# A change to a kernel

A Trainium2 kernel in Tile for eight cores. Each change is traced through the code before it is run; then its result is given, and at the end why.

## The inputs

From the reference program:

~~~python
kernel_name = 'mk_conv_preact_d2_conv_nchw256_7c378b'
~~~

The reference program's inputs, by name, type and shape, before any split over the cores:

~~~text
x: bfloat16 [2, 256, 64, 64]
L0_conv_gamma: bfloat16 [256]
L0_conv_beta: bfloat16 [256]
L0_conv_W_in: bfloat16 [1024, 256]
L0_conv_conv_w: bfloat16 [512, 1, 4]
L0_conv_conv_b: bfloat16 [512]
L0_conv_W_xp: bfloat16 [48, 512]
L0_conv_W_dt: bfloat16 [512, 16]
L0_conv_b_dt: bfloat16 [512]
L0_conv_A_log: bfloat16 [512, 16]
L0_conv_D: bfloat16 [512]
L0_conv_W_out: bfloat16 [256, 512]
L0_conv_W1: bfloat16 [1024, 256]
L0_conv_b1: bfloat16 [1024]
L0_conv_W2: bfloat16 [256, 1024]
L0_conv_b2: bfloat16 [256]
L1_conv_qkv_w: bfloat16 [768, 256]
L1_conv_qkv_b: bfloat16 [768]
~~~

## The kernel

This version passes the check below. Parts that the changes do not touch are left out, as marked.

~~~python
from concourse import mybir
import concourse.bass as bass
F32 = mybir.dt.float32
BF = mybir.dt.bfloat16
ALU = mybir.AluOpType
AF = mybir.ActivationFunctionType
AX = mybir.AxisListType
G8 = [list(range(8))]
SC = 32 ** -0.5
ENGS = (mybir.EngineType.PE, mybir.EngineType.Activation, mybir.EngineType.DVE)
ET = mybir.EngineType
THR = (50.0 * 32 ** 0.5) ** 2
LNEXP = "natural_log_exp_and_others"
def input_shard_spec():
    return {"L0_conv_A_log": (("core_a", "core_b", "hbm"), None)}
def kernel(tc, ins, outs):
    nc = tc.nc
    out = outs[0]
    x = ins["x"].rearrange("b c h w -> b c (h w)")
    W = {k[8:]: v for k, v in ins.items() if k != "x"}
    psp = nc.sync.partition_id()
    pdve = nc.vector.partition_id()
    from contextlib import ExitStack
    es = ExitStack()
    with es:
        cp = es.enter_context(tc.sbuf_pool(name="const", bufs=1))
        wk = es.enter_context(tc.sbuf_pool(name="work", bufs=1))
        dp = es.enter_context(tc.tile_pool(name="dram", bufs=2, space=bass.MemoryType.DRAM))
        misc = es.enter_context(tc.psum_pool(name="misc", bufs=2))
        yps = es.enter_context(tc.psum_pool(name="yps", bufs=1))
        sps = es.enter_context(tc.psum_pool(name="sps", bufs=2))
        pvp = es.enter_context(tc.psum_pool(name="pvp", bufs=1))
        def mp():
            return misc.tile([128, 512], F32, name="mp", tag="mp")
        def bc(ap, shape):
            return ap.to_broadcast(shape)
        xs = [cp.tile([128, 2, 4, 131], BF, name=f"xs{b}") for b in range(2)]
        with nc.allow_non_contiguous_dma(reason="small"):
            def xload(b):
                xb = x[b].rearrange("(ct p) t -> p ct t", p=128)
                nc.sync.dma_start(out=xs[b][:, :, 0, 3:131], in_=xb[:, :, bass.ds(psp * 128, 128)])
                nc.sync.dma_start(out=xs[b][:, :, 0, 0:3], in_=xb[:, :, bass.ds((psp * 128 + 4093) % 4096, 3)])
                for s in range(1, 4):
                    nc.sync.dma_start(out=xs[b][:, :, s, :], in_=xb[:, :, bass.ds(psp * 128 + (1024 * s - 3), 131)])
            xload(0)
            win_n = wk.tile([128, 4, 256], BF, name="win_n", tag="dtb", bufs=4)
            nc.scalar.dma_start(out=win_n[:], in_=W["W_in"][0:512].rearrange("(p b) c -> p b c", b=4))
            cw_n = cp.tile([128, 4, 4], BF, name="cw_n")
            nc.scalar.dma_start(out=cw_n[:], in_=W["conv_w"].rearrange("(p b) o k -> p b (o k)", b=4))
            wz_n = wk.tile([128, 4, 256], BF, name="wz_n", tag="dtb", bufs=4)
            nc.scalar.dma_start(out=wz_n[:], in_=W["W_in"][512:1024].rearrange("(p b) c -> p b c", b=4))
            wxp_n = wk.tile([48, 512], BF, name="wxp_n", tag="xy")
            nc.scalar.dma_start(out=wxp_n[:], in_=W["W_xp"][:, :])
            xload(1)
            wdt_n = cp.tile([128, 4, 16], BF, name="wdt_n")
            nc.sync.dma_start(out=wdt_n[:], in_=W["W_dt"].rearrange("(p b) r -> p b r", b=4))
            al16 = wk.tile([16, 8, 8], BF, name="al16", tag="y2", bufs=2)
            nc.sync.dma_start(out=al16[:], in_=W["A_log"].rearrange("(a b) (h n) -> a (b h) n", b=4, n=8))
            vecs = cp.tile([128, 3, 4], BF, name="vecs")
            for j, nm in enumerate(("conv_b", "b_dt", "D")):
                nc.sync.dma_start(out=vecs[:, j, :], in_=W[nm].rearrange("(p b) -> p b", b=4))
            gb = cp.tile([128, 3, 2], BF, name="gb")
            for j, nm in enumerate(("gamma", "beta", "b2")):
                nc.sync.dma_start(out=gb[:, j, :], in_=W[nm].rearrange("(ct p) -> p ct", p=128))
            wo_n = cp.tile([128, 2, 512], BF, name="wo_n", tag="qr0")
            w12_n = cp.tile([128, 2, 2048], BF, name="w12_n", tag="kr0")
            w1_n = w12_n[:, 0].rearrange("p (m c) -> p m c", c=256)
            w2_n = w12_n[:, 1].rearrange("p (k h) -> p k h", k=2)
            b1row = cp.tile([1, 1024], BF, name="b1row")
            nc.sync.dma_start(out=b1row[:], in_=W["b1"].rearrange("(o h) -> o h", o=1))
            wq_n = cp.tile([96, 256], BF, name="wq_n")
            nc.sync.dma_start(out=wq_n[:], in_=W["qkv_w"].rearrange("(z h) c -> z h c", z=3)[:, bass.ds(psp * 32, 32), :])
            bq_n = cp.tile([1, 3, 32], BF, name="bq_n")
            nc.sync.dma_start(out=bq_n[:], in_=W["qkv_b"].rearrange("(o z h) -> o z h", o=1, z=3)[:, :, bass.ds(psp * 32, 32)])
        ident = cp.tile([128, 128], BF, name="ident")
        nc.gpsimd.memset(ident[:], 1.0)
        nc.gpsimd.affine_select(out=ident[:], in_=ident[:], compare_op=ALU.is_equal, fill=0.0, base=0, pattern=[[-1, 128]], channel_multiplier=1)
        ones256 = cp.tile([128, 128], BF, name="ones256")
        nc.gpsimd.memset(ones256[:], 1.0 / 256.0)
        eps = cp.tile([128, 1], F32, name="eps")
        nc.gpsimd.memset(eps[:], 1e-5)
        gmat = cp.tile([128, 16, 8], F32, name="gmat")
# ... lines 83 to 85 left out
        mk = cp.tile([128, 8], F32, name="mk")
        nc.gpsimd.memset(mk[:], 1.0)
        nc.gpsimd.memset(mk[:, 0:1], 0.0)
        onerow = cp.tile([1, 128], BF, name="onerow")
        nc.gpsimd.memset(onerow[:], 1.0)
        hsel = cp.tile([128, 2], BF, name="hsel")
# ... lines 92 to 94 left out
        m16 = cp.tile([128, 8], F32, name="m16")
# ... lines 96 to 98 left out
        rep16 = cp.tile([16, 8, 16], BF, name="rep16")
        nc.gpsimd.tensor_copy(rep16[:], ident[0:16, 0:16].unsqueeze(1).to_broadcast([16, 8, 16]))
        sel2 = cp.tile([128, 2], F32, name="sel2")
# ... lines 102 to 104 left out
        sel = cp.tile([128, 4, 64], BF, name="sel")
        nc.gpsimd.memset(sel[:], 0.0)
        i2 = wk.tile([128, 2, 256], BF, name="i2", tag="hid")
        nc.gpsimd.memset(i2[:], 0.0)
        for ct in range(2):
            nc.gpsimd.tensor_copy(i2[:, ct, 128 * ct:128 * ct + 128], ident[:])
        brow = cp.tile([1, 3, 128], BF, name="brow")
# ... lines 112 to 114 left out
        wqt = cp.tile([128, 2, 3, 128], BF, name="wqt")
# ... lines 116 to 118 left out
        cwf = cp.tile([128, 16], F32, name="cwf")
        nc.vector.tensor_copy(cwf[:], cw_n[:].rearrange("p b k -> p (b k)"))
        diag = wk.tile([128, 16, 128], BF, name="diag", tag="h", bufs=3)
        for j in range(16):
            nc.vector.tensor_scalar(diag[:, j, :], ident[:], cwf[:, j:j + 1], None, ALU.mult)
        st = cp.tile([128, 4, 2], F32, name="st")
        stf = cp.tile([128, 4, 2], F32, name="stf")
        sta = wk.tile([128, 8, 8], F32, name="sta", tag="ym")
        for b in range(2):
            for ct in range(2):
                b6 = wk.tile([128, 6], F32, name="b6", tag="b6", bufs=4)
# ... lines 130 to 133 left out
        nc.vector.tensor_add(stf[:, :, 1], stf[:, :, 1], st[:, :, 1])
        with tc.collective(replica_groups=G8, shared_outs=[sta[:]], sems=1) as cc:
            inc = cc.remote_dma_broadcast_einops(sta[:], stf[:].rearrange("p a b -> p (a b)"), remote_sem=cc.sems[0], repeat="R p f -> S p R f")
            cc.wait_inc(cc.sems[0], inc, acquire=[sta[:]])
        seln = cp.tile([128, 16], F32, name="seln")
        nc.vector.tensor_reduce(seln[:], ident[:].rearrange("p (n a) -> p a n", a=16), axis=AX.X, op=ALU.add)
        wtap = cp.tile([128, 2, 4, 512], BF, name="wtap", tag="wtap")
        wzT = cp.tile([128, 2, 4, 128], BF, name="wzT")
        wxT = cp.tile([128, 4, 48], BF, name="wxT")
        wBC = cp.tile([128, 4, 32, 16], BF, name="wBC")
        wdT = cp.tile([16, 4, 128], BF, name="wdT")
        for b4 in range(4):
            ps = sps.tile([128, 1024], F32, name="sp", tag="sp")
# ... lines 147 to 150 left out
        for b4 in range(4):
            nc.gpsimd.tensor_copy(sel[:, b4, 16 * b4:16 * b4 + 16], seln[:])
        vf = cp.tile([128, 3, 4], F32, name="vf")
        nc.vector.tensor_copy(vf[:], vecs[:])
        gbf = cp.tile([128, 3, 2], F32, name="gbf")
        nc.vector.tensor_copy(gbf[:], gb[:])
        def gn(avg, k, nm):
            v = cp.tile([128, k], F32, name=nm + "v")
            r = cp.tile([128, k], F32, name=nm + "r")
            nmr = cp.tile([128, k], F32, name=nm + "n")
            m = avg[:, :, 0]
            nc.vector.tensor_mul(v[:], m, m)
            nc.vector.tensor_sub(v[:], avg[:, :, 1], v[:])
            nc.scalar.activation(v[:], v[:], AF.Ln, bias=eps[:])
            nc.scalar.activation(r[:], v[:], AF.Exp, scale=-0.5)
            nc.vector.scalar_tensor_tensor(nmr[:], m, -1.0, r[:], ALU.mult, ALU.mult)
            return r, nmr
        sred = cp.tile([128, 8], F32, name="sred")
        nc.vector.tensor_reduce(sred[:], sta[:].rearrange("p r f -> p f r"), axis=AX.X, op=ALU.add)
        ps = mp()
        nc.tensor.matmul(ps[:, 0:8], gmat[:].rearrange("p g e -> p (g e)"), sred[:], start=True, stop=True)
        avg1 = cp.tile([128, 4, 2], F32, name="avg1")
        nc.vector.tensor_scalar(avg1[:].rearrange("p a b -> p (a b)"), ps[:, 0:8], 0.125, None, ALU.mult)
        r1, nmr1 = gn(avg1, 4, "g1")
        def w_rest():
            ps = mp()
            psv = ps[:, 0:192].rearrange("p (b o) -> p b o", b=4)
            wxv = wxp_n[:].rearrange("o (p b) -> o b p", b=4)
            for b4 in range(4):
                nc.tensor.matmul(psv[:, b4, :], wxv[:, b4, :], ident[0:48, 0:48], start=True, stop=True)
            nc.scalar.copy(wxT[:], psv)
            nc.gpsimd.tensor_copy(wBC[:], wxT[:, :, 16:48].unsqueeze(3).to_broadcast([128, 4, 32, 16]))
            ps = mp()
            for b4 in range(4):
                nc.tensor.matmul(ps[0:16, b4 * 128:b4 * 128 + 128], wdt_n[:, b4, :], ident[:], start=True, stop=True)
            nc.scalar.copy(wdT[:].rearrange("r b p -> r (b p)"), ps[0:16, :])
        def w_z():
            for ct in range(2):
                ps = mp()
                for b4 in range(4):
                    nc.tensor.matmul(ps[:, b4 * 128:b4 * 128 + 128], wz_n[:, b4, ct * 128:ct * 128 + 128], ident[:], start=True, stop=True)
                nc.scalar.copy(wzT[:, ct].rearrange("p b q -> p (b q)"), ps[:])
        st_b = [dict() for _ in range(2)]
        def ln_a(b):
# ... lines 195 to 197 left out
            xg = wk.tile([128, 2, 524], BF, name="xg", tag="da", bufs=4)
            sq = wk.tile([128, 2, 524], BF, name="sq", tag="da", bufs=4)
            for ct in range(2):
                xf = xs[b][:, ct].rearrange("p s i -> p (s i)")
                k = 2 * b + ct
                nc.vector.tensor_scalar(xg[:, ct, :], xf, r1[:, k:k + 1], nmr1[:, k:k + 1], ALU.mult, ALU.add)
                nc.scalar.activation(sq[:, ct, :], xf, AF.Square, bias=nmr1[:, k:k + 1], scale=r1[:, k:k + 1])
            d["xg"], d["sq"] = xg, sq
            d["yn"] = cp.tile([128, 2, 4, 131], BF, name=f"yn{b}", tag="yn0" if b == 0 else "vt1")
        def ln_m(b, h):
            d = st_b[b]
            xg, sq = d["xg"], d["sq"]
            sl = slice(262 * h, 262 * h + 262)
            pp = sps.tile([128, 1024], F32, name="sp", tag="sp")
            pm, pe = pp[:, 0:262], pp[:, 512:774]
            for ct in range(2):
                nc.tensor.matmul(pm, ones256[:], xg[:, ct, sl], start=ct == 0, stop=ct == 1)
            for ct in range(2):
                nc.tensor.matmul(pe, ones256[:], sq[:, ct, sl], start=ct == 0, stop=ct == 1)
            d["lm", h] = pm, pe
        def ln_b(b, h):
# ... lines 219 to 222 left out
            va = wk.tile([128, 262], F32, name="va", tag="pe", bufs=4)
            rs = wk.tile([128, 262], F32, name="rs", tag="pe", bufs=4)
            xc = wk.tile([128, 2, 262], F32, name="xc", tag="h", bufs=3)
# ... lines 226 to 228 left out
            nc.vector.tensor_sub(va[:], pe, va[:])
            nc.scalar.activation(va[:], va[:], AF.Ln, bias=eps[:])
            nc.scalar.activation(rs[:], va[:], AF.Exp, scale=-0.5)
            d["ln", h] = xc, rs
        def ln_c(b, h):
            d = st_b[b]
            xc, rs = d["ln", h]
            sl = slice(262 * h, 262 * h + 262)
            yn = d["yn"]
            ynf = yn[:].rearrange("p c s i -> p c (s i)")
            nc.vector.tensor_mul(xc[:], xc[:], rs[:].unsqueeze(1).to_broadcast([128, 2, 262]))
            for ct in range(2):
                nc.vector.tensor_scalar(ynf[:, ct, sl], xc[:, ct], gbf[:, 0, ct:ct + 1], gbf[:, 1, ct:ct + 1], ALU.mult, ALU.add)
            if h == 0:
                nc.vector.tensor_scalar(yn[:, :, 0, 0:3], yn[:, :, 0, 0:3], mk[:, bass.ds(pdve, 1)], None, ALU.mult)
        def uz(b):
            d = st_b[b]
            if b == 0:
                d["u"] = cp.tile([128, 4, 4, 128], BF, name="u0")[:]
                d["sz"] = cp.tile([128, 4, 4, 128], BF, name="sz0")[:]
            else:
                t = cp.tile([128, 2, 4, 4, 128], BF, name="uz1", tag="kr1")
                d["u"], d["sz"] = t[:, 0], t[:, 1]
        def conv(b, pr, s0=0, n_s=4):
            d = st_b[b]
            yn, u = d["yn"], d["u"]
            w = 128 * n_s
            ps = sps.tile([128, 1024], F32, name="sp", tag="sp")
            for b2 in range(2):
                b4 = 2 * pr + b2
                pv = ps[:, 512 * b2:512 * b2 + w].rearrange("p (s i) -> p s i", s=n_s)
                n = 0
                for ct in range(2):
                    for k in range(4):
                        nc.tensor.matmul(pv, wtap[:, ct, b4, k * 128:k * 128 + 128], yn[:, ct, s0:s0 + n_s, k:k + 128], start=n == 0, stop=n == 7)
                        n += 1
            for b2 in range(2):
                b4 = 2 * pr + b2
                pv = ps[:, 512 * b2:512 * b2 + w].rearrange("p (s i) -> p s i", s=n_s)
                nc.scalar.activation(u[:, b4, s0:s0 + n_s], pv, AF.Silu, bias=vf[:, 0, b4:b4 + 1])
        def zgate(b, pr):
            d = st_b[b]
            yn, sz = d["yn"], d["sz"]
            ps = sps.tile([128, 1024], F32, name="sp", tag="sp")
            for b2 in range(2):
                b4 = 2 * pr + b2
                pv = ps[:, 512 * b2:512 * b2 + 512].rearrange("p (s i) -> p s i", s=4)
                for ct in range(2):
                    nc.tensor.matmul(pv, wzT[:, ct, b4, :], yn[:, ct, :, 3:131], start=ct == 0, stop=ct == 1)
            nc.scalar.activation(sz[:, 2 * pr:2 * pr + 2].rearrange("p b s i -> p (b s i)"), ps[:], AF.Silu)
        def pre_alloc(b):
            d = st_b[b]
            d["dd"] = wk.tile([128, 4, 8, 128], BF, name="dd", tag="dd")
            d["bct"] = wk.tile([128, 4, 4, 128], BF, name="bct", tag="bct")
            d["carry"] = cp.tile([128, 4, 2], BF, name=f"carry{b}")
        def xproj(b, s0=0, n_s=4):
            d = st_b[b]
            u, w = d["u"], 128 * n_s
            ps = mp()
            for b4 in range(4):
                nc.tensor.matmul(ps[0:16, 0:w], wxT[:, b4, 0:16], u[:, b4, s0:s0 + n_s].rearrange("p s i -> p (s i)"), start=b4 == 0, stop=b4 == 3)
            pdt = wk.tile([16, 512], BF, name="pdt", tag="t1")
            nc.vector.tensor_copy(pdt[:, 0:w], ps[0:16, 0:w])
            d["pdt"] = pdt
        def dtg(b, pr, s0=0, n_s=4):
            d = st_b[b]
            dd, pdt, u, w = d["dd"], d["pdt"], d["u"], 128 * n_s
            for b2 in range(2):
                b4 = 2 * pr + b2
                pv = mp()[:, 0:w]
                nc.tensor.matmul(pv, wdT[:, b4, :], pdt[:, 0:w], start=True, stop=True)
                nc.scalar.activation(dd[:, s0:s0 + n_s, 2 * b4, :], pv.rearrange("p (s i) -> p s i", s=n_s), AF.Softplus, bias=vf[:, 1, b4:b4 + 1])
        def dtm(b, s0=0, n_s=4):
            d = st_b[b]
            dd, u = d["dd"], d["u"]
            for b4 in range(4):
                nc.vector.tensor_mul(dd[:, s0:s0 + n_s, 2 * b4 + 1, :], dd[:, s0:s0 + n_s, 2 * b4, :], u[:, b4, s0:s0 + n_s])
        def bcg(b, j, eng, s0=0, n_s=4):
            d = st_b[b]
            u, bct, w = d["u"], d["bct"], 128 * n_s
            ps = mp()
            for b4 in range(4):
                nc.tensor.matmul(ps[:, 0:w], wBC[:, b4, 8 * j:8 * j + 8, :].rearrange("p n a -> p (n a)"), u[:, b4, s0:s0 + n_s].rearrange("p s i -> p (s i)"), start=b4 == 0, stop=b4 == 3)
            pv = ps[:, 0:w].rearrange("p (s i) -> p s i", s=n_s)
            if eng == "v":
                nc.vector.tensor_copy(bct[:, s0:s0 + n_s, j, :], pv)
            else:
                nc.scalar.copy(bct[:, s0:s0 + n_s, j, :], pv)
        def finish_pre(b):
            d = st_b[b]
            for b4 in range(4):
                nc.vector.tensor_scalar(d["u"][:, b4], d["u"][:, b4], vf[:, 2, b4:b4 + 1], None, ALU.mult)
            d["xa"] = cp.tile([128, 4, 8, 132], F32, name=f"xa{b}", tag="xa")
        def exch(b, s):
            d = st_b[b]
            dtx = dp.tile([16, 8, 8, 128], BF, name="dtx", tag="dtx", bufs=2)
            bcr = wk.tile([128, 8, 4, 128], BF, name="bcr", tag="bcr", bufs=2)
            with tc.collective(replica_groups=G8, shared_outs=[dtx[:], bcr[:]], sems=2, stream=f"b{b}") as cc:
                i2_ = cc.remote_dma_broadcast_einops(bcr[:], d["bct"][:, s].rearrange("p c i -> p (c i)"), remote_sem=cc.sems[1], repeat="R p f -> S p R f", strict_dest=False)
                cc.wait_inc(cc.sems[1], i2_, acquire=[bcr[:]])
                i1 = cc.remote_dma_broadcast_einops(dtx[:], d["dd"][:, s], remote_sem=cc.sems[0], rearrange="R (S a) j i -> S a j R i")
                cc.wait_inc(cc.sems[0], i1, acquire=[dtx[:]])
            for b4 in range(4):
                t = wk.tile([128, 2, 1024], BF, name="dtb", tag="dtb", bufs=4)
                nc.sync.dma_start(out=t[:].rearrange("p j t -> p (j t)"), in_=dtx[:, 2 * b4:2 * b4 + 2].rearrange("a j r i -> a (j r i)").unsqueeze(0).to_broadcast([8, 16, 2048]))
                d["dtb", 4 * s + b4] = t
            d["bcr", s] = bcr
        def A(b, k, nh):
            d = st_b[b]
            da = wk.tile([128, 1024], F32, name="da", tag="da", bufs=4)
            nc.scalar.activation(da[:], d["dtb", k][:, 0, :], AF.Exp, scale=aneg[:, 2 * (k % 4) + nh:2 * (k % 4) + nh + 1])
            d["da", k, nh] = da
        def Bm(b, k, pool=False):
            d = st_b[b]
            h = wk.tile([128, 2, 1024], BF, name="h", tag="h", bufs=3)
            bcr, dtb = d["bcr", k // 4], d["dtb", k]
            if pool:
                for nh in range(2):
                    e = nc.gpsimd if nh else nc.vector
                    e.tensor_mul(h[:, nh].rearrange("p (r i) -> p r i", r=8), dtb[:, 1, :].rearrange("p (r i) -> p r i", r=8), bcr[:, :, nh, :])
            else:
                nc.vector.tensor_mul(h[:].rearrange("p h (r i) -> p h r i", r=8),
                                     dtb[:, 1, :].rearrange("p (r i) -> p r i", r=8).unsqueeze(1).to_broadcast([128, 2, 8, 128]),
                                     bcr[:, :, 0:2, :].rearrange("p r h i -> p h r i"))
            d["h", k] = h
            d["hc", k] = wk.tile([128, 2, 1024], BF, name="hc", tag="hc", bufs=2)
        def Sc(b, k, nh, last=False):
            d = st_b[b]
            s, b4 = k // 4, k % 4
            h, hc = d["h", k], d["hc", k]
            init = 0.0 if s == 0 else d["carry"][:, b4, nh:nh + 1]
            nc.vector.tensor_tensor_scan(h[:, nh, :], d["da", k, nh][:], h[:, nh, :], init, ALU.mult, ALU.add)
            e = nc.vector if last else nc.gpsimd
            e.tensor_mul(hc[:, nh].rearrange("p (r i) -> p r i", r=8), h[:, nh].rearrange("p (r i) -> p r i", r=8), d["bcr", s][:, :, 2 + nh, :])
            if s < 3:
                nc.gpsimd.tensor_copy(d["carry"][:, b4, nh:nh + 1], h[:, nh, 1023:1024])
        def C(b, k):
            d = st_b[b]
            s, b4 = k // 4, k % 4
            if b4 == 0:
                d["yp"] = yps.tile([128, 512], F32, name="yp", tag="yp")
            yp, hc = d["yp"], d["hc", k]
            for nh in range(2):
                for hf in range(2):
                    nc.tensor.matmul(yp[64 * hf:64 * hf + 64, :], sel[:, b4, :],
                                     hc[:, nh, :].rearrange("p (r i) -> p r i", r=8)[:, :, 64 * hf:64 * hf + 64],
                                     start=b4 == 0 and nh == 0, stop=b4 == 3 and nh == 1, skip_group_check=True)
        def D(b, s, eng):
            d = st_b[b]
            ys = wk.tile([128, 8, 64], BF, name="ys", tag="ys", bufs=1)
            if eng == "v":
                nc.vector.tensor_copy(ys[:].rearrange("p r i -> p (r i)"), d["yp"][:])
            else:
                nc.scalar.copy(ys[:].rearrange("p r i -> p (r i)"), d["yp"][:])
            yt = wk.tile([128, 8, 64], BF, name="yt", tag="yt", bufs=1)
            with tc.collective(replica_groups=G8, shared_outs=[yt[:]], sems=1, stream=f"b{b}") as cc:
                i1 = cc.remote_dma_broadcast_einops(yt[:], ys[:], remote_sem=cc.sems[0], rearrange="R (j a) S i -> S (R a) j i", sizes={"a": 16})
                cc.wait_inc(cc.sems[0], i1, acquire=[yt[:]])
            d["yt", s] = yt
        woT = cp.tile([128, 4, 256], BF, name="woT")
        w1T = cp.tile([128, 2, 1024], BF, name="w1T")
        w2T = cp.tile([128, 8, 256], BF, name="w2T")
        bqf = cp.tile([128, 3], F32, name="bqf")
        xsel = cp.tile([128, 2, 64], BF, name="xsel")
        def w_out():
            wov = wo_n[:].rearrange("c ct (p b) -> c ct b p", b=4)
            for ct in range(2):
                ps = mp()
                for b4 in range(4):
                    nc.tensor.matmul(ps[:, b4 * 128:b4 * 128 + 128], wov[:, ct, b4, :], ident[:], start=True, stop=True)
                nc.scalar.copy(woT[:, :, ct * 128:ct * 128 + 128], ps[:].rearrange("p (b c) -> p b c", b=4))
            nc.vector.memset(xsel[:, :, 32:64], 0.0)
            nc.vector.tensor_copy(xsel[:, :, 0:32], i2[:, :, bass.ds(pdve * 32, 32)])
        def w_1(ct):
            for g in range(2):
                ps = mp()
                for m in range(4):
                    nc.tensor.matmul(ps[:, m * 128:m * 128 + 128], w1_n[:, 4 * g + m, ct * 128:ct * 128 + 128], ident[:], start=True, stop=True)
                nc.scalar.copy(w1T[:, ct, 512 * g:512 * g + 512], ps[:])
        def w_2(ct):
            for g in range(2):
                ps = mp()
                for m in range(4):
                    nc.tensor.matmul(ps[:, m * 128:m * 128 + 128], w2_n[:, ct, (4 * g + m) * 128:(4 * g + m) * 128 + 128], ident[:], start=True, stop=True)
                nc.scalar.copy(w2T[:, 4 * g:4 * g + 4, ct * 128:ct * 128 + 128], ps[:].rearrange("p (m c) -> p m c", m=4))
        def w_q():
# ... lines 415 to 427 left out
        def P1a(b, s):
            d = st_b[b]
            yt, ud = d["yt", s], d["u"]
            t1 = wk.tile([128, 4, 128], BF, name="t1", tag="t1", bufs=1)
            for hf in range(2):
                nc.vector.tensor_add(t1[:, :, 64 * hf:64 * hf + 64], yt[:, 4 * hf:4 * hf + 4, :], ud[:, :, s, 64 * hf:64 * hf + 64])
            ym = wk.tile([128, 4, 128], BF, name="ym", tag="ym", bufs=1)
            nc.vector.tensor_mul(ym[:], t1[:], d["sz"][:, :, s, :])
            d["ym"] = ym
        def PW(b):
            d = st_b[b]
            ym = d["ym"]
            ps = mp()
            for ct in range(2):
                for b4 in range(4):
                    nc.tensor.matmul(ps[:, ct * 128:ct * 128 + 128], woT[:, b4, ct * 128:ct * 128 + 128], ym[:, b4, :], start=b4 == 0, stop=b4 == 3)
            d["pw"] = ps
        def P1b(b, s):
            d = st_b[b]
            ps, yn = d["pw"], d["yn"]
            y2 = wk.tile([128, 2, 128], BF, name="y2", tag="y2", bufs=2)
            if b == 0:
                xy = wk.tile([128, 2, 128], F32, name="xy", tag="xy", bufs=1)[:]
            else:
                if s == 0:
                    hp = cp.tile([128, 2, 4, 512], BF, name="hp", tag="wtap")
                    d["hp"] = hp[:, 0].rearrange("p (s h) q -> p s (h q)", s=2)
                    d["xya"] = hp[:, 1].rearrange("p s q -> p (s q)").bitcast(F32).rearrange("p (s c i) -> p s c i", s=4, c=2)
                    for z in range(2):
                        d["hidv", z] = d["hp"][:, z].rearrange("p (m i) -> p m i", m=8)
                xy = d["xya"][:, s]
            nc.vector.tensor_add(xy, ps[:, 0:256].rearrange("p (c i) -> p c i", c=2), yn[:, :, s, 3:131])
            nc.vector.tensor_copy(y2[:], xy)
            for ct in range(2):
                nc.vector.scalar_tensor_tensor(xy[:, ct], xy[:, ct], gbf[:, 2, ct:ct + 1], xs[b][:, ct, s, 3:131], ALU.add, ALU.add)
            d["y2"], d["xyv", s] = y2, xy
            if b == 0 or s > 1:
                d["hidv", s] = wk.tile([128, 8, 128], BF, name="hid", tag="hid", bufs=1)[:]
        def P2a(b, s, g):
# ... lines 467 to 469 left out
            for m in range(4):
                o = ps[:, m * 128:m * 128 + 128]
                mm = 4 * g + m
                for ct in range(2):
                    nc.tensor.matmul(o, w1T[:, ct, mm * 128:mm * 128 + 128], y2[:, ct, :], start=ct == 0, stop=False)
                nc.tensor.matmul(o, b1row[:, mm * 128:mm * 128 + 128], onerow[:], start=False, stop=True)
            if b == 1 and s < 2:
                nc.vector.tensor_copy(d["hp"][:, s, 512 * g:512 * g + 512], ps[:])
            else:
                d["pg", g] = ps
        def G(b, s):
            d = st_b[b]
            for g in range(2):
                nc.scalar.activation(d["hidv", s][:, 4 * g:4 * g + 4, :].rearrange("p m i -> p (m i)"), d["pg", g][:], AF.Gelu)
            if b == 1 and s == 2:
                hp = d["hp"].rearrange("p s h -> p (s h)")
                nc.scalar.activation(hp, hp, AF.Gelu)
        def P2b(b, s):
            d = st_b[b]
            hid = d["hidv", s]
            ps = mp()
            for ct in range(2):
                for m in range(8):
                    nc.tensor.matmul(ps[:, ct * 128:ct * 128 + 128], w2T[:, m, ct * 128:ct * 128 + 128], hid[:, m, :], start=m == 0, stop=m == 7)
            d["pf", s] = ps
        def P3(b, s):
            d = st_b[b]
            ps, xy, xa = d["pf", s], d["xyv", s], d["xa"]
            pay32t = wk.tile([128, 132], F32, name="pay", tag="pay", bufs=2)
            pay = pay32t[:, 0:128].bitcast(BF)
            nc.vector.tensor_add(pay[:, 0:256], ps[:, 0:256], xy.rearrange("p c i -> p (c i)"))
            pst = wk.tile([128, 2, 2], F32, name="pst", tag="pst", bufs=2)
            pay32 = pay32t[:, 128:132].rearrange("p (c k) -> p c k", c=2)
            for ct in range(2):
                b6 = wk.tile([128, 6], F32, name="b6", tag="b6", bufs=4)
                nc.vector.bn_stats(out=b6[:], in_=pay[:, ct * 128:ct * 128 + 128])
                nc.vector.bn_aggr(out=pst[:, ct, :], in_=b6[:])
            nc.vector.tensor_copy(pay32[:, :, 0], pst[:, :, 0])
            nc.vector.tensor_mul(pst[:, :, 0], pst[:, :, 0], pst[:, :, 0])
            nc.vector.tensor_add(pay32[:, :, 1], pst[:, :, 0], pst[:, :, 1])
            with tc.collective(replica_groups=G8, shared_outs=[xa[:, s]], sems=1, stream=f"b{b}") as cc:
                i1 = cc.remote_dma_broadcast_einops(xa[:, s], pay32t[:], remote_sem=cc.sems[0], repeat="R p f -> S p R f")
                cc.wait_inc(cc.sems[0], i1, acquire=[xa[:, s]])
        def prep_a(b):
            d = st_b[b]
            sr = cp.tile([128, 4], F32, name="sr", tag="sr")
            x32 = d["xa"][:].rearrange("p s r f -> p (s r) f")[:, :, 128:132]
            nc.vector.tensor_reduce(sr[:], x32.rearrange("p q f -> p f q"), axis=AX.X, op=ALU.add)
            d["sr"] = sr
        def prep_b(b):
# ... lines 520 to 522 left out
            avg = cp.tile([128, 2, 2], F32, name="avg", tag="avg")
            nc.vector.tensor_scalar(avg[:].rearrange("p a b -> p (a b)"), ps[:, 0:4], 1.0 / 32.0, None, ALU.mult)
            m = avg[:, :, 0]
            v = cp.tile([128, 2], F32, name="g2v", tag="g2v")
            nc.vector.tensor_mul(v[:], m, m)
            nc.vector.tensor_sub(v[:], avg[:, :, 1], v[:])
            mh = cp.tile([128, 2, 2], BF, name="mh", tag="mh")
# ... lines 530 to 532 left out
        def prep_c(b):
            d = st_b[b]
            v = d["g2v"]
            nc.scalar.preload_act_table_set(LNEXP)
            r = cp.tile([128, 2], F32, name="g2r", tag="g2r")
            nc.scalar.activation(v[:], v[:], AF.Ln, bias=eps[:])
            nc.scalar.activation(r[:], v[:], AF.Exp, scale=-0.5)
            ws = cp.tile([128, 2, 384], BF, name="ws", tag="ws")
            for ct in range(2):
                nc.vector.tensor_scalar(ws[:, ct, :], wqt[:, ct].rearrange("p z o -> p (z o)"), r[:, ct:ct + 1], None, ALU.mult)
            d["ws"] = ws
        def prep_d(b):
# ... lines 545 to 550 left out
            bz = cp.tile([128, 3], F32, name=f"bz{b}")
# ... lines 552 to 556 left out
            d["qr"] = cp.tile([128, 4, 512], BF, name=f"qr{b}")
            d["xo"] = cp.tile([128, 4, 512], BF, name=f"xo{b}")
            d["kr"] = cp.tile([128, 4096], BF, name=f"kr{b}")
            d["vt"] = cp.tile([128, 32, 64], BF, name=f"vt{b}")
            nc.gpsimd.memset(d["vt"][:, :, 32:64], 1.0)
            d["ns"] = cp.tile([128, 4, 2, 8], F32, name="ns", tag="ns")
        def kev(b, c, n, ps, eng):
            d = st_b[b]
            o = d["kr"][:, 512 * c:512 * (c + n)]
            if eng == "a":
                nc.scalar.activation(o, ps, AF.Identity, bias=d["bz"][:, 1:2])
            else:
                nc.vector.tensor_scalar(o, ps, d["bz"][:, 1:2], None, ALU.add)
        def kmm(b, c, ps):
            d = st_b[b]
            s, hf = c // 2, c % 2
            for ct in range(2):
                nc.tensor.matmul(ps.rearrange("p (r i) -> p r i", r=4), d["ws"][:, ct, 128:256], d["xb"][s][:, 4 * hf:4 * hf + 4, 128 * ct:128 * ct + 128], start=ct == 0, stop=ct == 1)
        def K(b, c, eng="v"):
            ps = mp()
            kmm(b, c, ps[:])
            kev(b, c, 1, ps[:], eng)
        def KP(b, p, eng):
            ps = sps.tile([128, 1024], F32, name="sp", tag="sp")
            for hf in range(2):
                kmm(b, 2 * p + hf, ps[:, 512 * hf:512 * hf + 512])
            kev(b, 2 * p, 2, ps[:], eng)
        def Na(b, c):
            d = st_b[b]
            sk = wk.tile([128, 1024], BF, name="sk", tag="hid", bufs=1)
            sq = wk.tile([128, 512], BF, name="sq", tag="t1", bufs=1)
            k = d["kr"][:, 1024 * c:1024 * c + 1024]
            nc.vector.tensor_mul(sk[:], k, k)
            nc.vector.tensor_mul(sq[:], d["qr"][:, c], d["qr"][:, c])
            d["sk"], d["sq"] = sk, sq
        def Nb(b, c):
            d = st_b[b]
            ps = mp()
            for j in range(4):
                nc.tensor.matmul(ps[:, 2 * j:2 * j + 2], d["sq"][:, 128 * j:128 * j + 128], hsel[:], start=True, stop=True)
            for j in range(8):
                nc.tensor.matmul(ps[:, 8 + j:9 + j], d["sk"][:, 128 * j:128 * j + 128], hsel[:, 0:1], start=True, stop=True)
            nc.vector.tensor_copy(d["ns"][:, c], ps[:, 0:16].rearrange("p (z j) -> p z j", z=2))
        def Q(b, s):
            d = st_b[b]
            ws, xb, bz, qr = d["ws"], d["xb"], d["bz"], d["qr"]
            ps = mp()
            for h in range(2):
                for ct in range(2):
                    nc.tensor.matmul(ps[64 * h:64 * h + 64].rearrange("p (r i) -> p r i", r=4), ws[:, ct, 64 * h:64 * h + 64], xb[s][:, 4 * h:4 * h + 4, 128 * ct:128 * ct + 128], start=ct == 0, stop=ct == 1, skip_group_check=True)
            nc.vector.tensor_scalar(qr[:, s, :], ps[:], bz[:, 0:1], None, ALU.add)
        def X(b, s):
            d = st_b[b]
            xb, bz, xo = d["xb"], d["bz"], d["xo"]
            xp = mp()
            for h in range(2):
                for ct in range(2):
                    nc.tensor.matmul(xp[64 * h:64 * h + 64].rearrange("p (r i) -> p r i", r=4), xsel[:, ct, :], xb[s][:, 4 * h:4 * h + 4, 128 * ct:128 * ct + 128], start=ct == 0, stop=ct == 1, skip_group_check=True)
            nc.vector.tensor_scalar(xo[:, s, :], xp[:], bz[:, 2:3], None, ALU.add)
        def V(b, c):
            d = st_b[b]
            ws, xb, vt = d["ws"], d["xb"], d["vt"]
            ps = mp()
            for j in range(16):
                jj = 16 * c + j
                for ct in range(2):
                    nc.tensor.matmul(ps[:, 32 * j:32 * j + 32], xb[jj // 8][:, jj % 8, 128 * ct:128 * ct + 128], ws[:, ct, 256:288], start=ct == 0, stop=ct == 1)
            nc.vector.tensor_copy(vt[:, 16 * c:16 * c + 16, 0:32], ps[:].rearrange("p (j o) -> p j o", j=16))
        def guard(b):
            d = st_b[b]
            mx = cp.tile([128, 2], BF, name="gmx", tag="gmx")
            nc.vector.tensor_reduce(mx[:], d["ns"][:].rearrange("p c z j -> p z c j"), axis=AX.XY, op=ALU.max)
            ps = mp()
            for z in range(2):
                nc.tensor.matmul(ps[0:1, 128 * z:128 * z + 128], mx[:, z:z + 1], ident[:], start=True, stop=True)
            m2 = cp.tile([1, 2], F32, name="gm2", tag="gm2")
            nc.vector.tensor_reduce(m2[:], ps[0:1, 0:256].rearrange("p (z j) -> p z j", z=2), axis=AX.X, op=ALU.max)
            fl = cp.tile([1, 1], mybir.dt.int32, name="gfl", tag="gfl")
            nc.vector.tensor_scalar(fl[:], m2[:, 0:1], m2[:, 1:2], THR, ALU.mult, ALU.is_ge)
            d["fl"] = fl
        def true_max(b):
            d = st_b[b]
            qf, kr = d["qr"][:].rearrange("p b c -> p (b c)"), d["kr"]
            with tc.For_i(0, 2048, 128) as i:
                qs = wk.tile([128, 128], BF, name="qs", tag="t1", bufs=1)
                nc.vector.tensor_copy(qs[:], qf[:, bass.ds(i, 128)])
                for h in range(2):
                    q = qs[64 * h:64 * h + 32, :]
                    mm = wk.tile([128, 8], F32, name="mm", tag="b6", bufs=4)
                    for g in range(8):
                        sp = sps.tile([128, 1024], F32, name="sp", tag="sp")
                        nc.tensor.matmul(sp[:, 0:512], q, kr[64 * h:64 * h + 32, 512 * g:512 * g + 512], start=True, stop=True)
                        nc.vector.tensor_reduce(mm[:, g:g + 1], sp[:, 0:512], axis=AX.X, op=ALU.max)
                    m1 = wk.tile([128, 1], F32, name="m1", tag="pst", bufs=2)
                    nc.vector.tensor_reduce(m1[:], mm[:], axis=AX.X, op=ALU.max)
                    hl = wk.tile([128, 34], BF, name="hl", tag="y2", bufs=2)
# ... lines 653 to 655 left out
                    ps = sps.tile([128, 1024], F32, name="sp", tag="sp")
# ... lines 657 to 659 left out
        def redo(b, pv):
            d = st_b[b]
            kr = d["kr"]
            def one(k, v, start, stop):
                sp = sps.tile([128, 1024], F32, name="sp", tag="sp")
                for h in range(2):
                    nc.tensor.matmul(sp[:, 512 * h:512 * h + 512], k[64 * h:64 * h + 64, :], d["qr"][64 * h:64 * h + 64, 0, :], start=True, stop=True)
                pe = wk.tile([128, 1024], BF, name="pe", tag="pe", bufs=4)
                nc.scalar.activation(pe[:], sp[:], AF.Exp, scale=SC)
                for h in range(2):
                    nc.tensor.matmul(pv[64 * h:64 * h + 64, :], v, pe[:, 512 * h:512 * h + 512], start=start, stop=stop, skip_group_check=True)
            vf_ = d["vt"][:].rearrange("p j o -> p (j o)")
            one(kr[:, 0:128], vf_[:, 0:64], True, False)
            with tc.For_i(1, 31) as j:
                ks = wk.tile([128, 128], BF, name="ks", tag="t1", bufs=1)
                nc.vector.tensor_copy(ks[:], kr[:, bass.ds(j * 128, 128)])
                vs = wk.tile([128, 64], BF, name="vs", tag="y2", bufs=2)
                nc.vector.tensor_copy(vs[:], vf_[:, bass.ds(j * 64, 64)])
                one(ks, vs[:], False, False)
            one(kr[:, 3968:4096], vf_[:, 1984:2048], False, True)
        class Att:
            def __init__(self, b):
                self.b, self.d, self.i, self.sp, self.pend, self.ns = b, st_b[b], 0, {}, [], 0
                self.lim = 32
                self.later = []
                self.nxt = None
            def S(self):
                d, i = self.d, self.ns
                blk, j = divmod(i, 32)
                sp = sps.tile([128, 1024], F32, name="sp", tag="sp")
                for h in range(2):
                    nc.tensor.matmul(sp[:, 512 * h:512 * h + 512], d["kr"][64 * h:64 * h + 64, 128 * j:128 * j + 128], d["qr"][64 * h:64 * h + 64, blk, :], start=True, stop=True)
                self.sp[i] = sp
                self.ns += 1
            def E(self, sp):
                pe = wk.tile([128, 1024], BF, name="pe", tag="pe", bufs=4)
                nc.scalar.activation(pe[:], sp[:], AF.Exp, scale=SC)
                return pe
            def PV(self, j, pe, pv):
                for h in range(2):
                    nc.tensor.matmul(pv[64 * h:64 * h + 64, :], self.d["vt"][:, j, :], pe[:, 512 * h:512 * h + 512], start=j == 0, stop=j == 31, skip_group_check=True)
            def step(self):
                i = self.i
                blk, j = divmod(i, 32)
                while self.ns < min(i + 2, self.lim):
                    self.S()
                pe = self.E(self.sp.pop(i))
                if self.ns < min(i + 3, self.lim):
                    self.S()
# ... lines 709 to 719 left out
            def end(self):
                while self.pend:
                    self.pop()
                while self.later and self.b == 1:
                    self.later.pop(0)[1]()
            def pop(self):
                blk, j, pe = self.pend.pop(0)
                if j == 0:
                    self.pv = pvp.tile([128, 512], F32, name="pv", tag="pv")
                self.PV(j, pe, self.pv)
                if j == 31:
                    if blk == 0:
                        self.check()
                    self.norm(blk)
            def check(self):
                b, d = self.b, self.d
                if b == 0:
                    warm(10, woT[:, 0, :])
                flag = nc.values_load(d["fl"][0:1, 0:1], min_val=0, max_val=1)
                with tc.If(flag > 0):
                    true_max(b)
                    redo(b, self.pv)
                self.ns, self.lim = 32, 128
            def norm(self, blk):
                b, pv = self.b, self.pv
                pc = wk.tile([128, 512], F32, name="pc", tag="pc", bufs=1)
# ... lines 746 to 750 left out
                rr = wk.tile([128, 512], F32, name="rr", tag="rr", bufs=1)
# ... lines 752 to 763 left out
                def n2():
                    ps = mp()
                    for c in range(4):
                        nc.tensor.matmul(ps[:, 2 * c:2 * c + 2], pc[:, 128 * c:128 * c + 128], sel2[:], start=True, stop=True)
                    rec = wk.tile([128, 8], F32, name="rec", tag="rec")
                    rh = wk.tile([128, 2, 8], BF, name="rh", tag="rh")
                    nc.vector.reciprocal(rec[:], ps[:, 0:8])
                    nc.vector.tensor_copy(rh[:, 0], rec[:])
                    nc.vector.tensor_sub(rh[:, 1], rec[:], rh[:, 0])
                    t["rh"] = rh
                def n3():
                    ps = mp()
                    rh = t["rh"]
                    for h in range(2):
                        for c in range(4):
                            for z in range(2):
                                nc.tensor.matmul(ps[64 * h:64 * h + 64, 128 * c:128 * c + 128], rh[:, z, 2 * c + h:2 * c + h + 1].to_broadcast([128, 64]), ident[:], start=z == 0, stop=z == 1, skip_group_check=True)
                    nc.vector.tensor_mul(rr[:], pc[:], ps[:])
                    for h in range(2):
                        nc.vector.tensor_add(fo[:, 512 * h:512 * h + 512], rr[64 * h:64 * h + 32, :], xo[64 * h:64 * h + 32, blk, :])
                self.later += [(self.i + 2, n2), (self.i + 5, n3), (self.i + 10, lambda: self.send(blk, fo))]
            def send(self, blk, fo, h=None):
                b = self.b
                w = 1024 if h is None else 512
                c0 = 1024 * blk + 512 * (h or 0)
                fa = dp.tile([32, 8, w], BF, name="fa", tag="fa" if h is None else "fah", bufs=2)
                with tc.collective(replica_groups=G8, shared_outs=[fa[:]], sems=1, stream="out") as cc:
                    i1 = cc.remote_dma_broadcast_einops(fa[:], fo, remote_sem=cc.sems[0], repeat="R p f -> S p R f")
                    cc.wait_inc(cc.sems[0], i1, acquire=[fa[:]])
                nc.sync.dma_start(out=out[b].rearrange("(r c) h w -> c r (h w)", c=32)[:, :, c0:c0 + w], in_=fa[:])
        def warm(n, src):
            ps = mp()
            for _ in range(n):
                nc.tensor.matmul(ps[:, 0:256], ones256[:], src, start=True, stop=True)
# ... lines 798 to 809 left out
        ln_c(0, 1)
        xproj(0, 0, 2)
        for j in range(4):
            bcg(0, j, "v", 0, 2)
        dtg(0, 0, 0, 2)
        dtg(0, 1, 0, 2)
        dtm(0, 0, 2)
        with nc.allow_non_contiguous_dma(reason="small"):
            nc.scalar.dma_start(out=wo_n[:], in_=W["W_out"].rearrange("(ct p) d -> p ct d", p=128))
            nc.scalar.dma_start(out=w1_n, in_=W["W1"].rearrange("(m p) c -> p m c", p=128))
            nc.scalar.dma_start(out=w2_n, in_=W["W2"].rearrange("(ct p) h -> p ct h", p=128))
        exch(0, 0)
        exch(0, 1)
        ps = mp()
        nc.tensor.matmul(ps[:, 0:64], rep16[:].rearrange("a n c -> a (n c)"), al16[:].rearrange("a q n -> a (q n)"), start=True, stop=True)
        am = wk.tile([128, 8, 8], F32, name="am", tag="ys")
        nc.vector.tensor_mul(am[:], ps[:, 0:64].rearrange("p (q n) -> p q n", n=8), m16[:].unsqueeze(1).to_broadcast([128, 8, 8]))
        aneg = cp.tile([128, 8], F32, name="aneg")
# ... lines 828 to 842 left out
        for k in range(16):
# ... lines 844 to 856 left out
                P2b(0, s - 1)
            if k == 2:
                dtm(0, 2, 2)
            if k == 11:
                dtm(1)
            if k == 1:
                xproj(0, 2, 2)
            if k:
                C(0, k - 1)
            if b4 == 0 and s:
                D(0, s - 1, "a")
                if s < 3:
                    exch(0, s + 1)
            Sc(0, k, 1, last=k == 15)
            if b4 == 1 and s:
                P1a(0, s - 1)
                PW(0)
            if b4 == 2 and s:
                G(0, s - 1)
            if b4 == 3 and s and k < 15:
                P3(0, s - 1)
            if k == 0:
                conv(0, 0, 2, 2)
                conv(0, 1, 2, 2)
                zgate(0, 0)
                zgate(0, 1)
            if k == 1:
                dtg(0, 0, 2, 2)
                dtg(0, 1, 2, 2)
            if k == 2:
                for j in range(4):
# ... lines 888 to 893 left out
            if k == 4:
                w_2(0)
                w_2(1)
            if k == 5:
                uz(1)
                conv(1, 0)
            if k == 7:
                conv(1, 1)
            if k == 8:
                zgate(1, 0)
                zgate(1, 1)
            if k == 9:
                pre_alloc(1)
                xproj(1)
            if k == 10:
                dtg(1, 0)
                dtg(1, 1)
            if k == 11:
                bcg(1, 0, "a")
                bcg(1, 1, "a")
            if k == 12:
                bcg(1, 2, "a")
                bcg(1, 3, "a")
            if k == 13:
# ... lines 918 to 952 left out
        at = Att(0)
        task = {}
        def add(i, f, *a):
            task.setdefault(i, []).append((f, a))
# ... lines 957 to 972 left out
        T = {2: 4, 3: 12, 4: 20, 5: 27}
# ... lines 974 to 1031 left out
        at.nxt = Att(1)
# ... lines 1033 to 1040 left out
        at = at.nxt
# ... lines 1042 to 1049 left out
~~~

## The check

Each version is built for the chip and then run in the instruction-level simulator with its race detector on. The run must end, and the outputs must be finite and agree with the reference within bounds. A version can fail by a data race, a semaphore race, a deadlock, NaN or inf, wrong values, a read of memory that it has not written, or a refusal by the build. The simulator fills memory that was never written with NaN and refuses most reads of bytes that still belong to an earlier tile. Tile gives a tile its slot at its first write; tiles of one tag take their slots in the order in which the code first writes them, while other ready work may be reordered; a deadlock over slots is found when the kernel is built.

## Change 1, to the kernel above

~~~diff
--- before.py
+++ after.py
@@ -262,6 +262,12 @@
                     for k in range(4):
                         nc.tensor.matmul(pv, wtap[:, ct, b4, k * 128:k * 128 + 128], yn[:, ct, s0:s0 + n_s, k:k + 128], start=n == 0, stop=n == 7)
                         n += 1
+            d["cv", pr] = ps
+            if b == 0:
+                conv_a(b, pr, s0, n_s)
+        def conv_a(b, pr, s0=0, n_s=4):
+            d = st_b[b]
+            u, ps, w = d["u"], d["cv", pr], 128 * n_s
             for b2 in range(2):
                 b4 = 2 * pr + b2
                 pv = ps[:, 512 * b2:512 * b2 + w].rearrange("p (s i) -> p s i", s=n_s)
@@ -275,20 +281,30 @@
                 pv = ps[:, 512 * b2:512 * b2 + 512].rearrange("p (s i) -> p s i", s=4)
                 for ct in range(2):
                     nc.tensor.matmul(pv, wzT[:, ct, b4, :], yn[:, ct, :, 3:131], start=ct == 0, stop=ct == 1)
-            nc.scalar.activation(sz[:, 2 * pr:2 * pr + 2].rearrange("p b s i -> p (b s i)"), ps[:], AF.Silu)
+            d["zg", pr] = ps
+            if b == 0:
+                zgate_a(b, pr)
+        def zgate_a(b, pr):
+            d = st_b[b]
+            nc.scalar.activation(d["sz"][:, 2 * pr:2 * pr + 2].rearrange("p b s i -> p (b s i)"), d["zg", pr][:], AF.Silu)
         def pre_alloc(b):
             d = st_b[b]
             d["dd"] = wk.tile([128, 4, 8, 128], BF, name="dd", tag="dd")
             d["bct"] = wk.tile([128, 4, 4, 128], BF, name="bct", tag="bct")
             d["carry"] = cp.tile([128, 4, 2], BF, name=f"carry{b}")
-        def xproj(b, s0=0, n_s=4):
+        def xproj(b, s0=0, n_s=4, ev=True):
             d = st_b[b]
             u, w = d["u"], 128 * n_s
             ps = mp()
             for b4 in range(4):
                 nc.tensor.matmul(ps[0:16, 0:w], wxT[:, b4, 0:16], u[:, b4, s0:s0 + n_s].rearrange("p s i -> p (s i)"), start=b4 == 0, stop=b4 == 3)
-            pdt = wk.tile([16, 512], BF, name="pdt", tag="t1")
-            nc.vector.tensor_copy(pdt[:, 0:w], ps[0:16, 0:w])
+            d["xp"] = ps
+            if ev:
+                xproj_ev(b, w)
+        def xproj_ev(b, w=512):
+            d = st_b[b]
+            pdt = wk.tile([16, 512], BF, name="pdt", tag="xy" if b else "t1")
+            nc.vector.tensor_copy(pdt[:, 0:w], d["xp"][0:16, 0:w])
             d["pdt"] = pdt
         def dtg(b, pr, s0=0, n_s=4):
             d = st_b[b]
@@ -298,6 +314,17 @@
                 pv = mp()[:, 0:w]
                 nc.tensor.matmul(pv, wdT[:, b4, :], pdt[:, 0:w], start=True, stop=True)
                 nc.scalar.activation(dd[:, s0:s0 + n_s, 2 * b4, :], pv.rearrange("p (s i) -> p s i", s=n_s), AF.Softplus, bias=vf[:, 1, b4:b4 + 1])
+        def dtg_p(b, pr):
+            d = st_b[b]
+            ps = sps.tile([128, 1024], F32, name="sp", tag="sp")
+            for b2 in range(2):
+                nc.tensor.matmul(ps[:, 512 * b2:512 * b2 + 512], wdT[:, 2 * pr + b2, :], d["pdt"][:], start=True, stop=True)
+            d["dg", pr] = ps
+        def dtg_a(b, pr):
+            d = st_b[b]
+            for b2 in range(2):
+                b4 = 2 * pr + b2
+                nc.scalar.activation(d["dd"][:, :, 2 * b4, :], d["dg", pr][:, 512 * b2:512 * b2 + 512].rearrange("p (s i) -> p s i", s=4), AF.Softplus, bias=vf[:, 1, b4:b4 + 1])
         def dtm(b, s0=0, n_s=4):
             d = st_b[b]
             dd, u = d["dd"], d["u"]
@@ -814,10 +841,6 @@
         dtg(0, 0, 0, 2)
         dtg(0, 1, 0, 2)
         dtm(0, 0, 2)
-        with nc.allow_non_contiguous_dma(reason="small"):
-            nc.scalar.dma_start(out=wo_n[:], in_=W["W_out"].rearrange("(ct p) d -> p ct d", p=128))
-            nc.scalar.dma_start(out=w1_n, in_=W["W1"].rearrange("(m p) c -> p m c", p=128))
-            nc.scalar.dma_start(out=w2_n, in_=W["W2"].rearrange("(ct p) h -> p ct h", p=128))
         exch(0, 0)
         exch(0, 1)
         ps = mp()
@@ -857,8 +880,10 @@
                 P2b(0, s - 1)
             if k == 2:
                 dtm(0, 2, 2)
-            if k == 11:
+            if k == 10:
                 dtm(1)
+            if k == 7:
+                xproj_ev(1)
             if k == 1:
                 xproj(0, 2, 2)
             if k:
@@ -868,6 +893,15 @@
                 if s < 3:
                     exch(0, s + 1)
             Sc(0, k, 1, last=k == 15)
+            if k == 5:
+                conv_a(1, 0)
+                conv_a(1, 1)
+            if k == 6:
+                zgate_a(1, 0)
+                zgate_a(1, 1)
+            if k == 9:
+                dtg_a(1, 0)
+                dtg_a(1, 1)
             if b4 == 1 and s:
                 P1a(0, s - 1)
                 PW(0)
@@ -875,6 +909,11 @@
                 G(0, s - 1)
             if b4 == 3 and s and k < 15:
                 P3(0, s - 1)
+            if k == 0:
+                with nc.allow_non_contiguous_dma(reason="small"):
+                    nc.scalar.dma_start(out=wo_n[:], in_=W["W_out"].rearrange("(ct p) d -> p ct d", p=128))
+                    nc.scalar.dma_start(out=w1_n, in_=W["W1"].rearrange("(m p) c -> p m c", p=128))
+                    nc.scalar.dma_start(out=w2_n, in_=W["W2"].rearrange("(ct p) h -> p ct h", p=128))
             if k == 0:
                 conv(0, 0, 2, 2)
                 conv(0, 1, 2, 2)
@@ -894,24 +933,22 @@
             if k == 4:
                 w_2(0)
                 w_2(1)
-            if k == 5:
                 uz(1)
                 conv(1, 0)
-            if k == 7:
                 conv(1, 1)
-            if k == 8:
+            if k == 5:
                 zgate(1, 0)
                 zgate(1, 1)
-            if k == 9:
+            if k == 6:
+                xproj(1, ev=False)
+            if k == 8:
                 pre_alloc(1)
-                xproj(1)
+                dtg_p(1, 0)
+                dtg_p(1, 1)
             if k == 10:
-                dtg(1, 0)
-                dtg(1, 1)
-            if k == 11:
                 bcg(1, 0, "a")
                 bcg(1, 1, "a")
-            if k == 12:
+            if k == 11:
                 bcg(1, 2, "a")
                 bcg(1, 3, "a")
             if k == 13:
~~~

### Trace

1. The hunks in order.
- conv: the PSUM tile goes into `d["cv", pr]`. Its Silu moves to `conv_a`, called at once only for b == 0.
- zgate: the same with `d["zg", pr]` and `zgate_a`.
- xproj: the tile goes into `d["xp"]`. The copy becomes `xproj_ev`, and pdt takes tag "xy" for b = 1 (was "t1").
- `dtg_p` and `dtg_a`: dtg for b = 1 is split, and its output moves from two mp banks to one two-bank sp tile per pr.
- The W_out, W1 and W2 loads move from before `exch(0, 0)` to k == 0, after Sc.
- Loop: `dtm(1)` 11→10; `xproj_ev(1)` at 7; `conv_a` at 5, `zgate_a` at 6, `dtg_a` at 9; conv at 4, zgate at 5, xproj at 6; `pre_alloc(1)` and `dtg_p` at 8; bcg at 10 and 11.

2. Names and shapes. `conv_a` reads `d["u"]`, `d["cv", pr]` and w = 512 for b = 1. `uz(1)` stands before `conv(1, 0)` at k = 4, so `d["u"]` and `d["sz"]` exist. For b = 0, `conv(0, 0, 2, 2)` passes s0 and n_s through, so the half-width form is unchanged. `xproj_ev(b, w)` gets w = 256 in the half calls and 512 by default for b = 1; `pdt[:, 0:512]` is then fully written before `dtg_p` reads `d["pdt"][:]`. In `dtg_p`, lhsT is [16,128] and rhs [16,512], giving 512 fp32 per half of sp. The Trainium skill's PSUM page limits a matmul to one 2 KiB bank, and each half is exactly one. `start=True, stop=True` makes each its own group in its own bank. ACT and DVE read PSUM and write SBUF, which is legal.

3. Slots of "sp" (two). conv(1,0) and conv(1,1) fill both at the end of k = 4. Can anything needing sp come before they are read? At k = 5, `conv_a(1, 0)` and `conv_a(1, 1)` stand after Sc and before `zgate(1, 0)`, so zgate's two tiles follow the release. They are held to `zgate_a` at k = 6. At k = 8 dtg_p takes both, and k = 9 frees them with `dtg_a`. P2a's allocation is left out. Should it use sp at k = 6, its matmuls would wait for `zgate_a`, which needs only zgate's products and a free ACT; it does not need P2a. No cycle follows from that.

4. Slots of "mp" (two). xproj(1) takes one at the end of k = 6, after `G(0, 0)`, the reader of pg 0 and 1. It is held until `xproj_ev(1)`. P2b's condition is left out, but its call precedes the k tests, and P3(0, 0) reads `d["pf", 0]` at k = 7, so P2b(0, 0) has been written by then. One slot for xproj plus one for P2b makes two. At k = 7 no printed call asks for a third before P3.

5. Tag "xy", one slot, is the sharpest place. Bytes: wxp_n is 512 × 2 = 1024, xy is 2 × 128 × 4 = 1024, pdt is 512 × 2 = 1024, so the slot does not grow. Users in code order: wxp_n (w_rest), xy(0,0) from P1b after `PW(0)` of k = 5, then pdt(1) at k = 7.
The last reader of xy(0,0) is P3(0, 0): `nc.vector.tensor_add(pay[:, 0:256], ps[:, 0:256], xy...)`. P3 stands at k = 7 *after* `xproj_ev(1)`. Both run on VectorE. Does the copy, earlier in code, wait for a release that lies behind it on the same queue?
The copy cannot get its slot until P3's add is scheduled. The add needs P2b's PSUM tile, xy(0,0) and a "pay" slot of two. P2b needs hid from G(0,0) at k = 6 and the second mp slot (step 4). None of these needs pdt. First writes keep code order only within a tag, and the add writes tag "pay", so it is ready work that may be placed ahead of the blocked copy. Then xy is released, and the copy follows on the queue. The order becomes P2b, P3 add, pdt copy, dtg_p. Between them lies Sc(0,7,1), which does not use pdt either. The cycle does not form.
The next user is xy(0,1), after PW at k = 9. It waits for dtg_p at k = 8, which precedes it. dtg_p waits for pdt and the sp slots freed at k = 6. It closes.

6. dd and bct have one slot each. dd(1) is first written by `dtg_a(1, 0)` at k = 9. The last read of dd(0) is `exch(0, 3)`, called when b4 == 0 and s = 2, that is k = 8, earlier in code. Could that send wait on dtg_a? Its bcr slot is that of exch(0, 1), whose last readers are Sc at k = 7. That does not need dd(1). bct(1) comes at k = 10, after the same send.

7. dtm(1) at k = 10 reads dd planes 2·b4, written by dtg_a at k = 9, and u from conv_a at k = 5. bcg(1, ·) reads u at 10 and 11. A scaling of u(1) by finish_pre would spoil both if it came sooner; its call is left out. All consumers printed here moved earlier, so whatever followed dtm at k = 11 and bcg at k = 12 still follows them.

8. Is yn(1) ready for conv at k = 4? Its ln_c(1, ·) calls are in left-out lines. No printed line writes yn(1) at k = 4 or 5, so nothing printed puts the writer after the reader. This stays unseen.

9. The moved loads. wo_n and w12_n are now written at k = 0. The printed reader `w_2(0)` stands at k = 4, after them. The calls to w_1 and w_out are left out; the first printed needs are `PW(0)` at k = 5 (woT) and P2a later. Tile makes the readers wait for the DMA. The loads stay on the scalar queue, where HWDGE is available, and the destination tags qr0 and kr0 have their next tiles only in prep_d. The order closes where visible.

10. "kr1": uz(1) is its first tile, now at k = 4; the next is kr in prep_d(1). No earlier holder is printed. "t1" loses pdt(1), leaving P1a's tile alone there, which only loosens it.

11. Weighing. No certain fault was met. The riskiest new access is the pdt(1) write into the "xy" slot ahead of P3(0, 0); it closes because P3's `tensor_add(pay...)` depends only on P2b and xy and may be scheduled first. Were that not so, the failure would be a slot deadlock at build. The unseen placements of ln_c(1, ·) and w_out remain as lesser doubts. The forecast is that the version passes.

Verdict before the run: it passes the check (chance of passing: 75 in 100).

### Result

The version deadlocked.

~~~text
concourse.bass_interp.DeadlockException: Deadlock detected!
Tile pdt_1001 (needed by I-1002, InstTensorCopy from kernel.py::307) is waiting for a slot of tag 'xy' of pool 'work' (bufs=1); all of that tag's slots are held by xy_925.
Tile da_1028 (needed by I-1029, InstActivation from kernel.py::366) is waiting for a slot of tag 'da' (without tag= or offset=, a tile's tag is its name) of pool 'work' (bufs=4); all of that tag's slots are held by da_1026, da_915, da_973, da_975.
If the tiles on a line above must be live at the same time, raise bufs= for their tag or give some of them another tag.
Core 0, ins I-1007, InstTensorScalarPtr from kernel.py::387 deadlocked waiting for instruction I-1002, InstTensorCopy from kernel.py::307 to start in instruction I-1007
Core 0, ins I-1008, InstTensorTensor from kernel.py::389 deadlocked waiting for instruction I-1007, InstTensorScalarPtr from kernel.py::387 to complete in instruction I-1008
Core 0, ins I-1009, InstTensorCopy from kernel.py::391 deadlocked waiting for instruction I-1007, InstTensorScalarPtr from kernel.py::387 to complete in instruction I-1009
Core 0, ins I-1009, InstTensorCopy from kernel.py::391 deadlocked waiting for instruction I-1008, InstTensorTensor from kernel.py::389 to start in instruction I-1009
Core 0, ins I-1011, InstTensorTensor from kernel.py::527 deadlocked waiting for instruction I-1007, InstTensorScalarPtr from kernel.py::387 to start in instruction I-1011
Core 0, ins I-1014, InstBNStats from kernel.py::532 deadlocked waiting for instruction I-1011, InstTensorTensor from kernel.py::527 to complete in instruction I-1014
Core 0, ins I-1015, InstBNStatsAggregate from kernel.py::533 deadlocked waiting for instruction I-1014, InstBNStats from kernel.py::532 to complete in instruction I-1015
Core 0, ins I-1017, InstBNStats from kernel.py::532 deadlocked waiting for instruction I-1011, InstTensorTensor from kernel.py::527 to complete in instruction I-1017
[cut]
~~~

## Trying a fix

The message says that the copy I-1002 into pdt_1001 waits for the one "xy" slot, held by xy_925. At k = 7 `xproj_ev(1)` precedes `Sc(0, k, 1, last=k == 15)` and `P3(0, s - 1)`. The last reader of xy(0,0) is P3's `nc.vector.tensor_add(pay[:, 0:256], ...)`, I-1011. It waits for scan I-1007 to start, and I-1007 waits for I-1002: all three are on VectorE in code order. Step 5 found this ring but wrongly let the add overtake. The "da" line follows from it, since the stalled scan still holds a da tile. The list is cut. The set-off is `tag="xy" if b else "t1"`. The copy needs a slot whose last reader precedes it. "t1" is free after `P1a(0, 0)` at k = 5, and its next printed user is P1a at k = 9, after `dtg_p`, so the early copy can stay.

~~~diff
--- before.py
+++ after.py
@@ -304,5 +304,5 @@
         def xproj_ev(b, w=512):
             d = st_b[b]
-            pdt = wk.tile([16, 512], BF, name="pdt", tag="xy" if b else "t1")
+            pdt = wk.tile([16, 512], BF, name="pdt", tag="t1")
             nc.vector.tensor_copy(pdt[:, 0:w], d["xp"][0:16, 0:w])
             d["pdt"] = pdt
~~~

The copy then waits only for xproj's matmuls and for P1a(0, 0), both earlier. P1a(0, 1) at k = 9 waits for `dtg_p` at k = 8, whose sp slots `zgate_a` frees at k = 6, so no new ring closes. Both t1 tiles take 1024 bytes per partition, so space does not grow. The remaining risk is a fault hidden behind this one, such as the unprinted ln_c(1, ·) calls or the dd slot at k = 9. It weighs lightly. Chance of passing: 86 in 100.

The patched version passed the check.

The run confirms the cure for the check: the copy no longer waits for a later VectorE reader, with no run made on a chip. None of the hidden risks that the try names made the check fail. The patch gives up only the move of pdt(1) to "xy"; P1a(0, 1) must now wait for `dtg_p`'s reads. Keeping "xy" and calling `xproj_ev(1)` after P3 is another place, untested. The forecast's ln_c doubt rested on left-out lines.

## Why change 1 failed

The deciding rule comes from the message: these VectorE instructions keep their code order, each waiting for the one before it to start. The last reader of the slot's old holder must therefore not stand behind the copy on this engine. Before the change pdt(1) used "t1", whose earlier holder is P1a's tile, read by the `ym` multiply ahead of the copy on the same engine.

On a chip. The build stops while the instructions are being ordered, so no program exists and nothing reaches a chip.

The trace in hindsight. Step 5 found the exact place and the right reader, then closed it wrongly: "it is ready work that may be placed ahead of the blocked copy". That freedom was taken from the general statement that other ready work may be reordered, and never tested for two VectorE instructions.

The printed order showed where the fault could lie: the early call, `bufs=1` for xy, and `nc.vector` on both sides; that these VectorE instructions keep their code order comes from the message. In the patched version t1 has its last reader before the copy, the contrast to look for.

Step 11 repeated the error, though it named the failure that came: "Were that not so, the failure would be a slot deadlock at build". Step 4's P2b slot count and step 3's sp account are not contradicted by the message. Step 10 is also wrong that P1a's tile is left alone on "t1": the b = 0 pdt of `xproj_ev`, the sq of `Na`, qs in `true_max` and ks in `redo` carry that tag too, though this plays no part in the deadlock.

To carry over. When a tile moves to another tag, find the readers of the old holder whose slot it takes. A ring forms when such a reader is held behind the new first write, by the order of their engine or through something that waits for that write. A reader that stands later in code on another engine is a fault only if it waits for the blocked write in some such way. Do not count on the scheduler to lift a later reader over a blocked writer on the same engine where that engine's instructions keep their code order.
